# A change to a kernel

A Trainium2 kernel in raw Bass. Each change is traced through the code before it is run; then its result is given, and at the end why.

## The inputs

From the reference program:

~~~python
kernel_name = 'mk_adj_preln_d2_adj_r2_3ff606'
~~~

The reference program's inputs, by name, type and shape:

~~~text
x: float32 [4096, 128]
adj: float32 [4096, 4096]
L0_gnn_W: float32 [128, 128]
L0_gnn_b: float32 [128]
L1_gnn_gat_W: float32 [3, 128, 128]
L1_gnn_gat_a: float32 [3, 256, 1]
L1_gnn_edge_Wih: float32 [384, 128]
L1_gnn_edge_Whh: float32 [384, 128]
L1_gnn_edge_bih: float32 [384]
L1_gnn_edge_bhh: float32 [384]
L1_gnn_node_Wih: float32 [384, 128]
L1_gnn_node_Whh: float32 [384, 128]
L1_gnn_node_bih: float32 [384]
L1_gnn_node_bhh: float32 [384]
~~~

## The kernel

This version passes the check below. Parts that the changes do not touch are left out, as marked.

~~~python
from contextlib import ExitStack
import concourse.bass as bass
from concourse import mybir
from concourse.bass import ds
F32 = mybir.dt.float32
BF16 = mybir.dt.bfloat16
FP8 = mybir.dt.float8e4
U8 = mybir.dt.uint8
U32 = mybir.dt.uint32
I32 = mybir.dt.int32
ALU = mybir.AluOpType
ACT = mybir.ActivationFunctionType
AX = mybir.AxisListType
P = 128
N = 4096
NT = N // P
CH = 512
NC = N // CH
QT = CH // P
HEADS = 3
EPS = 1e-5
ALPHA = 0.2
GRP1 = 2
NG1 = NT // GRP1
RING1 = 4
ROUNDS = 4
RT = NT // ROUNDS
# ... lines 28 to 34 stand in the diff
POS_BITS, POS_VALUE = 0x40404040, 2.0
NEG_BITS, NEG_VALUE = 0x20202020, 0.125
WIN = 8
WIDTH = 140
KG = HEADS * WIN
RMAX = bass.bass_isa.ReduceOp.max
LN2 = 0.6931471805599453
MASKS = 4
HUGE = 1e30
COARSE = 1e6
# ... lines 45 to 51 stand in the diff
    def stand(self):
        self.eng.sem_inc(self.idle, 1)
    def step(self, ins, wait=True):
        ins.then_inc(self.sem, 1)
        self.at = self.at + 1
        if wait:
            self.eng.wait_ge(self.sem, self.at)
def build(nc, ins, out):
    ctx = ExitStack()
    with ctx:
        def sb(name, shape, dt):
            return ctx.enter_context(nc.sbuf_tensor(name, shape, dt))
        def sem(name):
            return ctx.enter_context(nc.semaphore(name))
        h_dram = nc.dram_tensor("h_scratch", (NC, P, QT * P), F32)
        hT_dram = nc.dram_tensor("hT_scratch", (NC, P, CH), F32)
        guard_dram = nc.dram_tensor("guard_scratch", (HEADS, N), F32)
        rden_dram = nc.dram_tensor("rden_scratch", (HEADS, N), F32)
        big = sb("big", [P, NT * N], U8)
        codes8 = big[:, :].rearrange("p (n t j) -> p n t j", n=NT, t=NT)
        code32 = big[:, :].bitcast(U32).rearrange("p (n t j) -> p n t j", n=NT, t=NT)
        x1 = sb("x1", [P, NT, P], F32)
        S = sb("S", [P, NT, P], F32)
# ... lines 75 to 77 left out
        ident = sb("ident", [P, P], F32)
        notI = sb("notI", [P, P], U8)
# ... lines 80 to 83 left out
        V = sb("V", [P, 2 * HEADS], F32)
# ... lines 85 to 87 left out
        sgn = sb("sgn", [P, 2, GRP1 * CH], BF16)
        wsum = sb("wsum", [P, NT, KG], F32)
        tops = sb("tops", [P, 96], F32)
        rows = sb("rows", [HEADS * NT, 2, P], F32)
        masks = S[:, :, :].bitcast(FP8).rearrange("p t j -> p (t j)").rearrange("p (b t j) -> p b t j", b=MASKS, t=NT)
        masks32 = S[:, :, :].bitcast(U32).rearrange("p t j -> p (t j)").rearrange("p (b t j) -> p b t j", b=MASKS, t=NT)
        r1 = ring1[:, :, :, :].rearrange("p a b c -> p (a b c)")
        mvW = r1[:, 0:2 * NT * KG * 3 // 2].bitcast(BF16).rearrange("p (s t c) -> p s t c", s=2, t=NT)
        tt = r1[:, 2304:2304 + NT * KG]
        mm = r1[:, 3072:3072 + NT * KG]
        t2 = wsum[:, :, :].rearrange("p t c -> p (t c)")
        ww = gx[:, :, :].rearrange("p a b -> p (a b)")[:, 0:NT * KG]
        mvU = sb("mvU", [P, 2, NT, 21], BF16)
# ... lines 101 to 116 left out
        ngB = over((2 * HEADS, CH))
        rdB = over((2 * HEADS, CH))
# ... lines 119 to 128 left out
        offdiag = small[:, 0:(2 * NC - 1) * P // 2].bitcast(BF16)
# ... lines 130 to 133 left out
        wide_acc = s_flat[:, 0:HEADS * CH]
        wide_ng = s_flat[:, HEADS * CH:2 * HEADS * CH]
        not_pos, not_neg = s_flat[:, 3072:3072 + CH], s_flat[:, 3072 + CH:3072 + 2 * CH]
        wide_args, wide_expo = r1[:, 0:HEADS * CH], r1[:, HEADS * CH:2 * HEADS * CH]
        all_ones = r1[:, 3840:3840 + P]
# ... lines 139 to 145 stand in the diff
        sd = small[:, 256:288]
        sq = small[:, 288:320]
# ... lines 148 to 156 left out
        bank = [ctx.enter_context(nc.psum_tensor(f"bank{i}", [P, CH], F32)) for i in range(8)]
# ... lines 158 to 160 left out
        const_ready = sem("const_ready")
        v_done = sem("v_done")
        v_ready = sem("v_ready")
        dve_own = sem("dve_own")
        dve_idle, pe_idle, pool_idle = sem("dve_idle"), sem("pe_idle"), sem("pool_idle")
# ... lines 166 to 173 left out
        a1_used_pe = sem("a1_used_pe")
        a1_used_act = sem("a1_used_act")
        sgn_ready = sem("sgn_ready")
        code_ready = sem("code_ready")
# ... lines 178 to 186 left out
        diag_ready = sem("diag_ready")
        mv_ready = sem("mv_ready")
# ... lines 189 to 195 stand in the diff
        arg4_ready = sem("arg4_ready")
        e_ready = sem("e_ready")
        w_ready = sem("w_ready")
        guard_stored = sem("guard_stored")
# ... lines 200 to 218 left out
        offd_ready = sem("offd_ready")
        a4_in = [sem(f"a4_in{i}") for i in range(RING)]
        gd_in = [sem(f"gd_in{i}") for i in range(2)]
        ext_ready = sem("ext_ready")
        all_ext = sem("all_ext")
        arg_ready = sem("arg_ready")
        exp_ready = sem("exp_ready")
        nat_ready = sem("nat_ready")
        rows_done = sem("rows_done")
        rows_ready = sem("rows_ready")
        pool_own = sem("pool_own")
# ... lines 230 to 237 stand in the diff
        wide_reduced = sem("wide_reduced")
        wide_arg = sem("wide_arg")
# ... lines 240 to 245 left out
        signed_own = sem("signed_own")
# ... lines 247 to 251 left out
        def _(sp):
# ... lines 253 to 271 left out
            def steady(jc, groups):
                for g in range(groups):
                    sp.wait_ge(a1_used_pe, jc * NG1 + (g + 1))
                    sp.wait_ge(a1_used_act, jc * NG1 + (g + 1))
                    ahead = g + RING1
# ... lines 277 to 291 left out
            for dst, name in ((wih[:, 0], "edge_WihT"), (wih[:, 1], "node_WihT"), (whh[:, 0], "edge_WhhT"),
                              (whh[:, 1], "node_WhhT"), (gatw, "gat_W"), (bias, "bias")):
                sp.dma_start(dst, ins[name]).then_inc(late_in, 16)
            def load4(c, g, slot):
                src = aT_v[c, :, g * GRP:(g + 1) * GRP, :] if isinstance(c, int) else \
                    aT_v[ds(c, 1), :, g * GRP:(g + 1) * GRP, :].rearrange("o p t j -> (o p) t j")
                sp.dma_start(a4[:, slot, :, :], src).then_inc(a4_in[slot], 16)
            sp.wait_ge(flags_ready, 1)
            wide = sp.value_load(is_wide, min_val=0, max_val=1)
# ... lines 301 to 309 stand in the diff
            with sp.Else():
                for g in range(RING):
                    sp.wait_ge(mask_ready, NT + -(-(g + 1) * GRP * CH * 4 // N))
                    load4(0, g, g)
                sp.wait_ge(mask_ready, NT + -(-(RING * GRP * CH * 4 + NT * P * 4) // N))
                sp.dma_start(h_dst, h_src).then_inc(h_in, 16)
                sp.wait_ge(rows_ready, 1)
                for s, dst in enumerate((guard_dram, rden_dram)):
                    sp.dma_start(dst[:, :].rearrange("k (t p) -> t k p", p=P), rows[:, s, :]).then_inc(guard_stored, 16)
                sp.wait_ge(guard_stored, 32)
            def load_rows(c, par):
                for src, dst in ((guard_dram, ngB), (rden_dram, rdB)):
                    where = slice(c * CH, (c + 1) * CH) if isinstance(c, int) else ds(c * CH, CH)
                    at = slice(par * HEADS, (par + 1) * HEADS) if isinstance(par, int) else ds(par * HEADS, HEADS)
                    sp.dma_start(dst[:, at, :], src[:, where].partition_broadcast(P)).then_inc(gd_in[0], 16)
            sp.dma_start(rdB[:, 0:HEADS, :], rden_dram[:, 0:CH].partition_broadcast(P)).then_inc(gd_in[0], 16)
            def chunk_loads(c, groups, first=False, last=False):
                for g in groups:
                    if g == 4 and not last:
                        if not first:
                            sp.wait_ge(nn_taken, c * HEADS)
                        load_rows(c + 1, (c + 1) % 2)
                    if g == 6:
                        if not first:
                            sp.wait_ge(yT_done, c)
                        sp.dma_start(hTc, hT_dram[ds(c, 1), :, :].rearrange("o p j -> (o p) j")).then_inc(hT_in, 16)
                    if last and g >= NG - RING:
                        continue
                    sp.wait_ge(tile_done, c * NT + (4 + GRP * (g + 1)))
# ... lines 339 to 347 left out
        def _(pe):
            pe.wait_ge(const_ready, 2)
            pe.wait_ge(w0_in, 16)
            def transpose_x(i):
                for b in range(2):
                    pe.wait_ge(g0_ready, 2 * i + b + 1)
                    for q in range(QT):
                        last = nc.tensor.transpose(bank[4 + b][:, q * P:(q + 1) * P], gx[:, b * QT + q, :], ident[:, :])
                    last.then_inc(g0T_done, 1)
            def support(i):
                for b in range(2):
                    pe.wait_ge(g0T_ready, 2 * i + b + 1)
                    for q in range(QT):
                        last = nc.tensor.matmul(bank[2 + b][:, q * P:(q + 1) * P], gT[:, b, q * P:(q + 1) * P], w0[:, :],
# ... lines 362 to 398 left out
            for s in range(2):
                for k in range(HEADS):
                    c = s * HEADS + k
                    last = nc.tensor.matmul(bank[7][:, c:c + 1], wT[:, k, :], av[:, c:c + 1], start=True, stop=True)
# ... lines 403 to 418 left out
            def mask_products(moving, cols, turn0, sides):
                depth = MASKS // sides
                with pe.Fori(0, NT // depth) as i:
                    for b in range(depth):
                        n = i * depth + (turn0 + b)
                        pe.wait_ge(mask_ready, n + 1)
                        pe.wait_ge(sums_taken, n + (MASKS + 1 - depth))
                        pe.sem_inc(pe_idle, 1)
                        for s in range(sides):
                            for it in range(NT):
                                last = nc.tensor.matmul(bank[b][:, 0:cols], masks[:, b * sides + s, it, :],
# ... lines 430 to 436 stand in the diff
            with pe.If(negatives > 0):
# ... lines 438 to 445 stand in the diff
            with pe.Else():
                mask_products(mvW, KG * 3, NT, 1)
            def a4_support(c, it):
                g, r = it // GRP, it % GRP
                if r == 0:
                    pe.wait_ge(a4_clean, c * NG + (g + 1))
                if it == 0 and not (isinstance(c, int) and c == 0):
                    pe.wait_ge(sup_taken, c)
# ... lines 454 to 461 stand in the diff
                        pe.wait_ge(nn_taken, c * HEADS + (k + 1 - HEADS))
                    last = nc.tensor.matmul(bank[k][:, :], h[:, it, :], wgt[:, it % RING, k, :],
                                            start=(it == 0), stop=(it == NT - 1))
                last.then_inc(tile_done, 1)
            def spread_guards():
# ... lines 467 to 475 stand in the diff
                    pe.wait_ge(wide_sum, c + 1)
                    for k in range(HEADS):
                        last = nc.tensor.matmul(bank[k][:, :], all_ones, wide_acc[:, k * CH:(k + 1) * CH],
                                                start=True, stop=True)
                    last.then_inc(wide_total, 1)
                pe.wait_ge(h_in, 16)
                for it in range(AHEAD):
                    a4_support(0, it)
# ... lines 484 to 493 stand in the diff
                    last = nc.tensor.matmul(bank[b][:, :], whh[:, cell, gate, :], hTc, start=True, stop=(b == 4))
                return last
            def after(e, it):
# ... lines 497 to 499 left out
                if it == 1:
                    pe.wait_ge(nn_taken, e * HEADS)
                    for k in range(HEADS):
                        last = nc.tensor.matmul(bank[7][:, :], gatw[:, k, :], nn[k], start=(k == 0), stop=(k == HEADS - 1))
                    last.then_inc(es_done, 1)
                if it == 3:
                    pe.wait_ge(sup_taken, e)
                    for b, gate in ((5, 0), (6, 1)):
                        last = nc.tensor.matmul(bank[b][:, :], wih[:, 0, gate, :], sup, start=False, stop=True)
# ... lines 509 to 512 left out
                if it == 12:
                    pe.wait_ge(cand_ready, e * 2 - 1)
                    hidden(1)
                    for b, gate in ((5, 0), (6, 1)):
                        last = nc.tensor.matmul(bank[b][:, :], wih[:, 1, gate, :], es, start=False, stop=True)
                    last.then_inc(gate_done, 1)
                    nc.tensor.matmul(bank[7][:, :], wih[:, 1, 2, :], es, start=True, stop=True).then_inc(ni_done, 1)
                if it == 23:
                    pe.wait_ge(ysum_ready, e)
                    for q in range(QT):
                        last = nc.tensor.transpose(bank[4][:, q * P:(q + 1) * P], mix[:, q * P:(q + 1) * P], ident[:, :])
                    last.then_inc(yT_done, 1)
# ... lines 525 to 530 stand in the diff
                    tile(c, it)
                    after(c, it)
# ... lines 533 to 535 left out
        def _(act):
            def signs(jc, groups):
                for g in groups:
                    act.wait_ge(a1_in[g % RING1], jc * (16 * NG1 // RING1) + 16 * (g // RING1 + 1))
# ... lines 540 to 600 left out
            negatives = act.value_load(any_neg, min_val=0, max_val=1)
            act.wait_ge(arg_ready, 1)
            nc.scalar.activation(ww, t2, ACT.Exp).then_inc(exp_ready, 1)
            with act.If(negatives > 0):
                act.wait_ge(arg_neg_ready, 1)
# ... lines 606 to 616 stand in the diff
                with act.Fori(0, NC) as c:
                    for it in range(NT):
                        for s in range(2):
                            for k in range(HEADS):
                                at = slice(k * CH, (k + 1) * CH)
# ... lines 622 to 625 left out
                    for k in range(HEADS):
                        at = slice(k * CH, (k + 1) * CH)
                        act.dma_start(guard_dram[k:k + 1, ds(c * CH, CH)], wide_ng[0:1, at]).then_inc(wide_stored, 16)
                        act.dma_start(rden_dram[k:k + 1, ds(c * CH, CH)], wide_args[0:1, at]).then_inc(wide_stored, 16)
# ... lines 630 to 636 stand in the diff
                    act.wait_ge(arg4_ready, n)
                    act.wait_ge(w_ready, n)
                    nc.scalar.activation(expo[:, it % 2, k, :], args[:, it % 2, k, :], ACT.Exp,
                                         bias=scores[:, it, k:k + 1]).then_inc(e_ready, 1)
            def after(e, it):
                if it == 2:
                    act.wait_ge(tile_done, e * NT + 4)
                    nc.scalar.copy(sup, bank[3][:, :]).then_inc(sup_taken, 1)
# ... lines 645 to 661 left out
                if it == 28:
                    act.wait_ge(ot_ready, e)
                    act.dma_start(out_v[ds(e - 1, 1)].rearrange("o p q d -> (o p) q d"), ot.rearrange("p (q d) -> p q d", q=QT))\
                       .then_inc(out_stored, 16)
            def act_chunk(c, e=None):
                for it in range(NT):
# ... lines 668 to 673 stand in the diff
                act_chunk(c, c)
            for it in range(NT):
                after(NC, it)
# ... lines 677 to 685 stand in the diff
                    own.step(nc.vector.bn_stats(stats[:, t, :], x1[:, t, :]), wait=(t == (i + 1) * RT - 1))
                for t in range(i * RT, (i + 1) * RT):
                    own.step(nc.vector.bn_aggr(mv[:, t, :], stats[:, t, :]), wait=(t == (i + 1) * RT - 1))
                variance(i * RT, RT)
            def variance(at, n):
                nc.vector.tensor_scalar(sd[:, at:at + n], mv[:, at:at + n, 1], EPS, None, ALU.add).then_inc(var_ready, 1)
# ... lines 692 to 712 left out
                    nc.vector.tensor_scalar(gx[:, b * QT:(b + 1) * QT, :], gx[:, b * QT:(b + 1) * QT, :], 0.0, None, ALU.max)\
                      .then_inc(g0_ready, 1)
# ... lines 715 to 726 stand in the diff
                own.step(nc.vector.tensor_tensor(c, c, bank[1][:, :].rearrange("p (q d) -> p q d", q=QT), ALU.add))
                own.stand()
                for q in range(QT):
                    own.step(nc.vector.bn_stats(stats[:, q, :], x1[:, ds(done * QT - QT + q, 1), :]), wait=(q == QT - 1))
                own.stand()
                for q in range(QT):
                    own.step(nc.vector.bn_aggr(mv[:, q, :], stats[:, q, :]), wait=(q == QT - 1))
# ... lines 734 to 758 left out
            base = own.at
            with dve.Fori(1, NC) as jc:
# ... lines 761 to 765 left out
                codes(jc, range(6, 13))
                take_u(jc)
# ... lines 768 to 785 stand in the diff
                own.step(nc.vector.tensor_copy(piece(1), rest))
                own.step(nc.vector.tensor_tensor(piece(2), rest, piece(1), ALU.subtract))
            dve.wait_ge(u_ready, NC)
            flat = lambda a: a.rearrange("p t s -> p (t s)")
            own.step(nc.vector.tensor_scalar(mm[:, 0:NT * 6], flat(u6), 1 / POS_VALUE, None, ALU.mult))
# ... lines 791 to 834 stand in the diff
            both = scores[:, :, 0:2 * HEADS].rearrange("p t k -> p k t")
            own.step(nc.vector.tensor_reduce(tops[:, 0:6], both, AX.X, ALU.max), wait=False)
# ... lines 837 to 842 stand in the diff
            for at in (16, 22):
                own.step(nc.vector.tensor_scalar(tops[:, at + 3:at + 6], tops[:, at + 3:at + 6], tops[:, 29:30], None, ALU.add), wait=False)
            dve.wait_ge(dve_own, own.at)
# ... lines 846 to 858 stand in the diff
            for g in range(WIN):
                own.step(nc.vector.tensor_scalar(bg[:, :, g], tops[:, 36:39], 1.0 - WIDTH / 2 - WIDTH * g, None, ALU.add),
                         wait=(g == WIN - 1))
            t4 = tt.rearrange("p (t k g) -> p t k g", t=NT, k=HEADS)
            bgb = bg[:, None, :, :].to_broadcast([P, NT, HEADS, WIN])
            def window_weights(s, e, value, asked, given):
                own.step(nc.vector.tensor_tensor(t4, e[:, :, :, None].to_broadcast([P, NT, HEADS, WIN]), bgb, ALU.subtract))
                nc.vector.tensor_scalar(t2, tt, WIDTH / 2, -WIDTH / 2, ALU.min, ALU.max).then_inc(asked, 1)
# ... lines 867 to 871 left out
            window_weights(0, pos, POS_VALUE, arg_ready, exp_ready)
            at = own.at
            with dve.If(negatives > 0):
                window_weights(1, neg, NEG_VALUE, arg_neg_ready, exp_neg_ready)
# ... lines 876 to 881 stand in the diff
            own.step(nc.vector.tensor_copy(mm, tt.bitcast(I32)))
            own.step(nc.vector.tensor_scalar(tt, mm, 0.0, -HUGE, ALU.is_equal, ALU.mult), wait=False)
            own.step(nc.vector.tensor_scalar(mm, mm, LN2, -126 * LN2, ALU.mult, ALU.add))
            own.step(nc.vector.tensor_tensor(tt, tt, mm, ALU.add))
            own.step(nc.vector.tensor_tensor(t4, t4, bgb, ALU.add))
            gd = guard
            rd = rden
            own.step(nc.vector.tensor_reduce(gd, tt.rearrange("p (c g) -> p c g", g=WIN), AX.X, ALU.max))
# ... lines 890 to 909 stand in the diff
                wo = Chain(dve, wide_own, dve_idle)
                bound = (caps, rden.rearrange("p (t k) -> p t k", t=NT))
                for b, e in zip(bound, (pos, neg)):
                    wo.step(nc.vector.tensor_scalar(b, e, -1.0, None, ALU.mult), wait=False)
# ... lines 914 to 916 left out
                with dve.Fori(0, NC) as c:
# ... lines 918 to 933 left out
                    for it in range(NT):
                        for s in range(2):
# ... lines 936 to 938 left out
                            for k in range(HEADS):
                                dve.wait_ge(wide_exp, c * (NT * 2 * HEADS) + ((it * 2 + s) * HEADS + k + 1))
                                dve.sem_inc(dve_idle, 1)
# ... lines 942 to 944 left out
                    dve.sem_inc(wide_sum, 1)
                    dve.wait_ge(wide_total, c + 1)
                    for k in range(HEADS):
                        wo.step(nc.vector.tensor_scalar(head(wide_args, k), bank[k][:, :], 1e-20, float(HEADS), ALU.max, ALU.mult),
# ... lines 949 to 955 stand in the diff
            own.step(nc.vector.tensor_scalar(cap, tops[:, 70:71], -1.0, 1.0, ALU.mult, ALU.add))
            own.step(nc.vector.tensor_scalar(caps, pos, -1.0, cap, ALU.mult, ALU.add), wait=False)
            b4 = bias.rearrange("p (c s g) -> p c s g", c=2, s=2)
            own.step(nc.vector.tensor_tensor(hbias.rearrange("p (c g) -> p c g", c=2), b4[:, :, 0, 0:2], b4[:, :, 1, 0:2], ALU.add))
# ... lines 960 to 1024 left out
            def dve_chunk(c, signed, e=None):
# ... lines 1026 to 1028 left out
                for it in range(NT):
                    if it + 1 < NT:
                        if signed and (it + 1) % GRP == 0:
                            find_neg(c, (it + 1) // GRP)
                        arguments(c, it + 1, signed)
# ... lines 1034 to 1039 stand in the diff
                dve_chunk(0, signed)
                base, so_base = own.at, so.at
                with dve.Fori(1, NC) as c:
                    own.at = c * OWN4 + (base - OWN4)
                    so.at = c * SIGNED_OWN + (so_base - SIGNED_OWN)
                    dve.wait_ge(gd_in[0], c * 32 + 16)
                    dve_chunk(c, signed, c)
                own.at = base + OWN4 * (NC - 1)
# ... lines 1048 to 1054 stand in the diff
                so.step(nc.vector.tensor_copy(kept, pos))
# ... lines 1056 to 1061 stand in the diff
        @block.gpsimd
        def _(pool):
            nc.gpsimd.memset(ident[:, :], 0.0).then_inc(pool_own, 1)
            pool.wait_ge(pool_own, 1)
# ... lines 1066 to 1072 stand in the diff
            pool.sem_inc(sums_taken, MASKS)
            pool.sem_inc(tile_done, RING)
            pool.sem_inc(e_ready, 2 * HEADS)
            pool.sem_inc(w_ready, 2 * HEADS)
            pool.sem_inc(out_stored, 16)
            pool.wait_ge(neg_found, 1)
            nc.gpsimd.partition_all_reduce(tops[:, 81:82], tops[:, 80:81], P, RMAX).then_inc(neg_reduced, 1)
            pool.wait_ge(ext_ready, 1)
            nc.gpsimd.partition_all_reduce(tops[:, 16:29], tops[:, 0:13], P, RMAX).then_inc(all_ext, 1)
# ... lines 1082 to 1088 stand in the diff
            wide = pool.value_load(is_wide, min_val=0, max_val=1)
            with pool.If(wide > 0):
                with pool.Fori(0, NC) as c:
                    pool.wait_ge(wide_max, c + 1)
                    pool.sem_inc(pool_idle, 1)
                    nc.gpsimd.partition_all_reduce(wide_ng, wide_acc, P, RMAX).then_inc(wide_reduced, 1)
            with pool.Else():
                pool.sem_inc(pool_idle, 1)
# ... lines 1097 to 1156 left out
~~~

## The check

Each version is built for the chip and then run in the instruction-level simulator with its race detector on. The run must end, and the outputs must be finite and agree with the reference within bounds. A version can fail by a data race, a semaphore race, a deadlock, NaN or inf, wrong values, a read of memory that it has not written, or a refusal by the build. The simulator fills memory that was never written with NaN and refuses most reads of bytes that still belong to an earlier tile.

## Change 1, to the kernel above

~~~diff
--- before.py
+++ after.py
@@ -28,7 +28,8 @@
 RG = RT // GRP1
 GRP = 4
 NG = NT // GRP
-AHEAD = 16
+DEN_AT = 16
+AHEAD = 9
 RING = 4
 CODE_STEP, CODE_ZERO = 80.0, 128.0
 POS_CODE, NEG_CODE = CODE_ZERO + CODE_STEP, CODE_ZERO - CODE_STEP
@@ -45,7 +46,7 @@
 WIDE_OWN = 2 + NT * (2 + 2 * HEADS) + 1 + NT * 2 * HEADS * 2 + HEADS
 SIGNED_OWN = 2 * NG + 3 * NT * HEADS
 OWN4 = 6
-OWN1 = 1 + 2 * QT + 5 + QT
+OWN1 = 1 + 2 * QT + 5 + QT + NG1
 class Chain:
     def __init__(self, eng, sem, idle):
         self.eng, self.sem, self.idle, self.at = eng, sem, idle, 0
@@ -139,7 +140,8 @@
         gdiag = [s_flat[:, k * CH:(k + 1) * CH] for k in range(HEADS)]
         cap = tops[:, 74:75]
         any_neg = tops[0:1, 82:83].bitcast(I32)
-        least = wsum[:, :, :].rearrange("p t c -> p (t c)").bitcast(BF16)[:, 0:GRP1 * CH]
+        bits_flat = wsum[:, :, :].rearrange("p t c -> p (t c)")[:, 0:GRP1 * CH // 4]
+        any_bits = bits_flat.bitcast(U32).rearrange("p (n t j) -> p n t j", n=QT, t=GRP1)
         is_wide, is_signed = tops[0:1, 72:73].bitcast(I32), tops[0:1, 73:74].bitcast(I32)
         stats = small[:, 0:NT * 6].rearrange("p (t s) -> p t s", t=NT)
         mv = small[:, 192:192 + NT * 2].rearrange("p (t s) -> p t s", t=NT)
@@ -189,7 +191,6 @@
         mask_ready = sem("mask_ready")
         mask_used = sem("mask_used")
         sums_taken = sem("sums_taken")
-        S_free = sem("S_free")
         late_in = sem("late_in")
         a4_clean = sem("a4_clean")
         tile_done = sem("tile_done")
@@ -230,8 +231,10 @@
         xdg_in = sem("xdg_in")
         sp_idle, act_idle = sem("sp_idle"), sem("act_idle")
         flags_ready = sem("flags_ready")
+        den_own = sem("den_own")
         gdiag_ready, g_spread, ng0_ready, ng0_in = sem("gdiag_ready"), sem("g_spread"), sem("ng0_ready"), sem("ng0_in")
         arg_neg_ready, exp_neg_ready = sem("arg_neg_ready"), sem("exp_neg_ready")
+        neg_own = sem("neg_own")
         neg_found, neg_reduced, neg_known = sem("neg_found"), sem("neg_reduced"), sem("neg_known")
         wide_own = sem("wide_own")
         wide_max = sem("wide_max")
@@ -301,9 +304,10 @@
             h_src = h_dram[:, :, :].rearrange("c p j -> p c j")
             h_dst = h.rearrange("p (c q) d -> p c (q d)", c=NC)
             with sp.If(wide > 0):
-                sp.wait_ge(rows_ready, 1)
                 sp.wait_ge(wide_done, 1)
                 sp.dma_start(ngB[:, 0:HEADS, :], guard_dram[:, 0:CH].partition_broadcast(P)).then_inc(ng0_in, 16)
+                sp.wait_ge(ng0_in, 16)
+                sp.sem_inc(ng0_ready, HEADS)
                 for g in range(RING):
                     load4(0, g, g)
                 sp.dma_start(h_dst, h_src).then_inc(h_in, 16)
@@ -430,7 +434,6 @@
                                                         moving[:, s, it, :], start=(s == 0 and it == 0),
                                                         stop=(s == sides - 1 and it == NT - 1))
                         last.then_inc(mask_used, 1)
-            nc.tensor.drain().then_inc(S_free, 1)
             pe.wait_ge(neg_known, 1)
             negatives = pe.value_load(any_neg, min_val=0, max_val=1)
             pe.wait_ge(mv_ready, 1)
@@ -438,8 +441,6 @@
                 mask_products(mvU, 21, 0, 2)
             with pe.Else():
                 mask_products(mvU, 21, 0, 1)
-            pe.wait_ge(flags_ready, 1)
-            wide = pe.value_load(is_wide, min_val=0, max_val=1)
             pe.wait_ge(mv_ready, 2)
             with pe.If(negatives > 0):
                 mask_products(mvW, KG * 3, NT, 2)
@@ -454,8 +455,10 @@
                 nc.tensor.matmul(bank[3][:, :], h[:, it, :], a4[:, g % RING, r, :], start=(it == 0), stop=(it == NT - 1))
             def tile(c, it):
                 first = isinstance(c, int) and c == 0
-                if not (first and it < AHEAD):
+                if not first:
                     a4_support(c, it)
+                elif it + AHEAD < NT:
+                    a4_support(c, it + AHEAD)
                 for k in range(HEADS):
                     pe.wait_ge(w_ready, c * (NT * HEADS) + (6 + it * HEADS + k + 1))
                     if it == 0 and not first:
@@ -467,9 +470,12 @@
                 for k in range(HEADS):
                     pe.wait_ge(gdiag_ready, k + 1)
                     nc.tensor.matmul(bank[4 + k][:, :], all_ones, gdiag[k], start=True, stop=True).then_inc(g_spread, 1)
+            def guards_to_rows():
                 pe.wait_ge(nat_ready, 1)
                 nc.tensor.transpose(bank[7][0:HEADS * NT, 0:P], nguard, ident[:, :])
                 nc.tensor.transpose(bank[7][0:HEADS * NT, P:2 * P], rden, ident[:, :]).then_inc(rows_done, 1)
+            pe.wait_ge(flags_ready, 1)
+            wide = pe.value_load(is_wide, min_val=0, max_val=1)
             with pe.If(wide > 0):
                 spread_guards()
                 with pe.Fori(0, NC) as c:
@@ -484,10 +490,10 @@
             with pe.Else():
                 pe.wait_ge(h_in, 16)
                 pe.wait_ge(sums_taken, MASKS + 2 * NT)
-                for it in range(AHEAD // 2):
+                for it in range(AHEAD - 3):
                     a4_support(0, it)
                 spread_guards()
-                for it in range(AHEAD // 2, AHEAD):
+                for it in range(AHEAD - 3, AHEAD):
                     a4_support(0, it)
             def hidden(cell):
                 for b, gate in ((5, 0), (6, 1), (4, 2)):
@@ -525,6 +531,8 @@
             pe.wait_ge(late_in, 96)
             for it in range(NT):
                 tile(0, it)
+                if it == DEN_AT + 3:
+                    guards_to_rows()
             with pe.Fori(1, NC) as c:
                 after(c, "start")
                 for it in range(NT):
@@ -606,11 +614,6 @@
                 nc.scalar.activation(ww, t2, ACT.Exp).then_inc(exp_neg_ready, 1)
             with act.Else():
                 act.sem_inc(act_idle, 1)
-            act.wait_ge(arg_ready, 2)
-            nc.scalar.activation(ww, tt, ACT.Exp).then_inc(exp_ready, 1)
-            for k in range(HEADS):
-                act.wait_ge(g_spread, k + 1)
-                nc.scalar.copy(ngB[:, k, :], bank[4 + k][:, :]).then_inc(ng0_ready, 1)
             act.wait_ge(flags_ready, 1)
             wide = act.value_load(is_wide, min_val=0, max_val=1)
             with act.If(wide > 0):
@@ -630,7 +633,9 @@
                 act.wait_ge(wide_stored, 32 * HEADS * NC)
                 act.sem_inc(wide_done, 1)
             with act.Else():
-                act.sem_inc(act_idle, 1)
+                for k in range(HEADS):
+                    act.wait_ge(g_spread, k + 1)
+                    nc.scalar.copy(ngB[:, k, :], bank[4 + k][:, :]).then_inc(ng0_ready, 1)
             def exponentials(c, it):
                 for k in range(HEADS):
                     n = c * (NT * HEADS) + (it * HEADS + k + 1)
@@ -668,6 +673,9 @@
                     exponentials(c, it)
                     if e is not None:
                         after(e, it)
+                    elif it == DEN_AT + 1:
+                        act.wait_ge(arg_ready, 2)
+                        nc.scalar.activation(ww, tt, ACT.Exp).then_inc(exp_ready, 1)
             act.wait_ge(hb_ready, 1)
             act_chunk(0)
             with act.Fori(1, NC) as c:
@@ -677,9 +685,9 @@
             act.wait_ge(out_stored, 16 + 16 * NC)
         @block.vector
         def _(dve):
-            own = Chain(dve, dve_own, dve_idle)
+            own, no = Chain(dve, dve_own, dve_idle), Chain(dve, neg_own, dve_idle)
             dve.sem_inc(code_ready, 2)
-            own.step(nc.vector.memset(least, 0.0))
+            own.step(nc.vector.memset(any_bits, 0))
             def stats_of_x(i):
                 dve.wait_ge(xin_done[i], 16)
                 for t in range(i * RT, (i + 1) * RT):
@@ -715,12 +723,13 @@
             def codes(jc, groups):
                 for g in groups:
                     dve.wait_ge(a1_used_act, jc * NG1 + (g + 1))
-                    dve.wait_ge(code_ready, jc * NG1 + (g + 2))
-                    nc.vector.tensor_tensor(least, least, sgn[:, g % 2, :], ALU.min)
                     nc.vector.tensor_scalar(
                         codes8[:, ds(jc * QT, QT), g * GRP1:(g + 1) * GRP1, :].rearrange("p n t j -> p t n j"),
                         sgn[:, g % 2, :].rearrange("p (t n j) -> p t n j", t=GRP1, n=QT), CODE_STEP, CODE_ZERO,
                         ALU.mult, ALU.add).then_inc(code_ready, 1)
+                    dve.wait_ge(code_ready, jc * NG1 + (g + 3))
+                    own.step(nc.vector.tensor_tensor(any_bits, any_bits, code32[:, ds(jc * QT, QT), g * GRP1:(g + 1) * GRP1, :],
+                                                     ALU.bitwise_or), wait=False)
             def residual(done):
                 dve.wait_ge(o_nat, done)
                 c = x1[:, ds(done * QT - QT, QT), :]
@@ -768,18 +777,65 @@
                 codes(jc, range(13, NG1))
             own.at = base + OWN1 * (NC - 1)
             dve.wait_ge(code_ready, 2 + NG1 * NC)
-            nc.vector.tensor_reduce(tops[:, 80:81], least, AX.X, ALU.min, negate=True).then_inc(neg_found, 1)
+            no.step(nc.vector.tensor_scalar(bits_flat.bitcast(U32), bits_flat.bitcast(U32), NEG_BITS, None, ALU.bitwise_and))
+            no.step(nc.vector.tensor_copy(t2[:, 256:512], bits_flat.bitcast(I32)))
+            no.step(nc.vector.tensor_reduce(tops[:, 80:81], t2[:, 256:512], AX.X, ALU.max))
+            nc.vector.tensor_scalar(tops[:, 80:81], tops[:, 80:81], 1.0, None, ALU.min).then_inc(neg_found, 1)
             residual(NC)
             dve.wait_ge(neg_reduced, 1)
             nc.vector.tensor_copy(tops[:, 82:83].bitcast(I32), tops[:, 81:82]).then_inc(neg_known, 1)
             normalise(NC)
             dve.wait_ge(neg_known, 1)
             negatives = dve.value_load(any_neg, min_val=0, max_val=1)
+            dve.wait_ge(code_ready, 2 + NG1 * NC)
+            diag = big[:, :].bitcast(U32).rearrange("p (b j) -> p b j", j=P // 4)[:, ::NT + 1, :]
+            own.step(nc.vector.tensor_tensor(diag, diag, notI[:, :].bitcast(U32)[:, None, :].to_broadcast([P, NT, P // 4]),
+                                             ALU.bitwise_and), wait=False)
+            depth_of = lambda sides: MASKS // sides
+            def make_masks(n, b, turn0, sides):
+                dve.wait_ge(mask_used, n + (turn0 + MASKS + 1 - depth_of(sides)))
+                for s, bits in enumerate((POS_BITS, NEG_BITS)[:sides]):
+                    last = nc.vector.tensor_scalar(masks32[:, b * sides + s, :, :],
+                                                   code32[:, ds(n, 1), :, :].rearrange("p o t j -> p (o t) j"),
+                                                   bits, None, ALU.bitwise_and)
+                last.then_inc(mask_ready, 1)
+            def masks_ahead(turn0, some):
+                with dve.If(negatives > 0):
+                    dve.sem_inc(dve_idle, 1)
+                    for n in some:
+                        if n < depth_of(2) - 1:
+                            make_masks(n, n, turn0, 2)
+                with dve.Else():
+                    for n in some:
+                        make_masks(n, n, turn0, 1)
+            def mask_sums(turn0, cols, dst):
+                def turns(sides):
+                    depth = depth_of(sides)
+                    ahead = depth - 1
+                    def take(n, b):
+                        dve.wait_ge(mask_used, n + (turn0 + MASKS + 1))
+                        nc.vector.tensor_reduce(dst[:, ds(n, 1), :], bank[b][:, 0:cols].rearrange("p (c r) -> p c r", r=3),
+                                                AX.X, ALU.add).then_inc(sums_taken, 1)
+                    with dve.Fori(0, NT // depth - 1) as i:
+                        for b in range(depth):
+                            make_masks(i * depth + (b + ahead), (b + ahead) % depth, turn0, sides)
+                            take(i * depth + b, b)
+                    make_masks(NT - 1, depth - 1, turn0, sides)
+                    for b in range(depth):
+                        take(NT - depth + b, b)
+                with dve.If(negatives > 0):
+                    turns(2)
+                with dve.Else():
+                    turns(1)
+                dve.wait_ge(sums_taken, turn0 + MASKS + NT)
+            own.step(nc.vector.memset(all_ones, 1.0), wait=False)
+            own.step(nc.vector.memset(mvU[:, 0, :, 18:21], 0.0), wait=False)
+            own.step(nc.vector.memset(mvU[:, 1, :, 19:21], 0.0), wait=False)
+            own.step(nc.vector.memset(mvU[:, 1, :, 18:19], 1 / NEG_VALUE), wait=False)
+            dve.wait_ge(dve_own, own.at)
+            dve.wait_ge(a1_used_pe, NG1 * NC)
+            masks_ahead(0, range(MASKS - 1))
             take_u(NC)
-            assert own.at == base + OWN1 * NC, own.at - base
-            dve.wait_ge(code_ready, 2 + NG1 * NC)
-            diag = big[:, :].rearrange("p (b j) -> p b j", j=P)[:, ::NT + 1, :]
-            own.step(nc.vector.tensor_tensor(diag, diag, notI[:, None, :].to_broadcast([P, NT, P]), ALU.mult), wait=False)
             def pieces(value, piece, rest):
                 own.step(nc.vector.tensor_copy(piece(0), value))
                 own.step(nc.vector.tensor_tensor(rest, value, piece(0), ALU.subtract))
@@ -791,44 +847,9 @@
             mvU5 = mvU[:, :, :, :].rearrange("p s t (c r) -> p s t c r", r=3)
             split = lambda a: a.rearrange("p (t c) -> p t c", t=NT)
             pieces(split(mm[:, 0:NT * 6]), lambda r: mvU5[:, 0, :, 0:6, r], split(tt[:, 0:NT * 6]))
-            own.step(nc.vector.memset(mvU[:, 0, :, 18:21], 0.0), wait=False)
-            own.step(nc.vector.memset(mvU[:, 1, :, 19:21], 0.0), wait=False)
-            own.step(nc.vector.memset(mvU[:, 1, :, 18:19], 1 / NEG_VALUE), wait=False)
             own.step(nc.vector.tensor_scalar(mvU[:, 1, :, 0:9], mvU[:, 0, :, 9:18], POS_VALUE / NEG_VALUE, None, ALU.mult), wait=False)
             nc.vector.tensor_scalar(mvU[:, 1, :, 9:18], mvU[:, 0, :, 0:9], POS_VALUE / NEG_VALUE, None, ALU.mult)\
               .then_inc(mv_ready, 1)
-            def mask_sums(turn0, cols, dst):
-                def turns(sides):
-                    depth = MASKS // sides
-                    def make(n, b):
-                        dve.wait_ge(mask_used, n + (turn0 + MASKS + 1 - depth))
-                        for s, bits in enumerate((POS_BITS, NEG_BITS)[:sides]):
-                            last = nc.vector.tensor_scalar(masks32[:, b * sides + s, :, :],
-                                                           code32[:, ds(n, 1), :, :].rearrange("p o t j -> p (o t) j"),
-                                                           bits, None, ALU.bitwise_and)
-                        last.then_inc(mask_ready, 1)
-                    def take(n, b):
-                        dve.wait_ge(mask_used, n + (turn0 + MASKS + 1))
-                        nc.vector.tensor_reduce(dst[:, ds(n, 1), :], bank[b][:, 0:cols].rearrange("p (c r) -> p c r", r=3),
-                                                AX.X, ALU.add).then_inc(sums_taken, 1)
-                    ahead = depth - 1
-                    for n in range(ahead):
-                        make(n, n)
-                    with dve.Fori(0, NT // depth - 1) as i:
-                        for b in range(depth):
-                            make(i * depth + (b + ahead), (b + ahead) % depth)
-                            take(i * depth + b, b)
-                    make(NT - 1, depth - 1)
-                    for b in range(depth):
-                        take(NT - depth + b, b)
-                with dve.If(negatives > 0):
-                    turns(2)
-                with dve.Else():
-                    turns(1)
-                dve.wait_ge(sums_taken, turn0 + MASKS + NT)
-            own.step(nc.vector.memset(all_ones, 1.0), wait=False)
-            dve.wait_ge(S_free, 1)
-            dve.wait_ge(dve_own, own.at)
             mask_sums(0, 21, scores)
             own.step(nc.vector.scalar_tensor_tensor(flat(scores), flat(scores), ALPHA, flat(scores), ALU.mult, ALU.max))
             pos, neg = scores[:, :, 0:HEADS], scores[:, :, HEADS:2 * HEADS]
@@ -837,6 +858,7 @@
             own.step(nc.vector.tensor_reduce(tops[:, 6:12], both, AX.X, ALU.min, negate=True), wait=False)
             nc.vector.tensor_reduce(tops[:, 12:13], scores[:, :, 6:7].rearrange("p t k -> p k t"), AX.X, ALU.max)\
               .then_inc(ext_ready, 1)
+            masks_ahead(NT, range(1))
             dve.wait_ge(all_ext, 1)
             own.step(nc.vector.tensor_scalar(tops[:, 29:30], tops[:, 28:29], 1.0, None, ALU.min))
             own.step(nc.vector.tensor_scalar(tops[:, 29:30], tops[:, 29:30], 1.0, HUGE, ALU.subtract, ALU.mult))
@@ -846,13 +868,6 @@
             for at in (16, 22):
                 own.step(nc.vector.tensor_tensor(tops[:, at:at + 3], tops[:, at:at + 3], tops[:, at + 3:at + 6], ALU.max), wait=False)
             dve.wait_ge(dve_own, own.at)
-            own.step(nc.vector.tensor_tensor(tops[:, 64:67], tops[:, 16:19], tops[:, 22:25], ALU.add), wait=False)
-            own.step(nc.vector.tensor_tensor(tops[:, 67:70], tops[:, 16:19], tops[:, 22:25], ALU.max))
-            own.step(nc.vector.tensor_scalar(tops[:, 64:67], tops[:, 64:67], WIN * WIDTH - 4.0, None, ALU.is_gt), wait=False)
-            own.step(nc.vector.tensor_scalar(tops[:, 67:70], tops[:, 67:70], COARSE, None, ALU.is_gt))
-            own.step(nc.vector.tensor_reduce(tops[:, 70:71], tops[:, 64:70], AX.X, ALU.max), wait=False)
-            own.step(nc.vector.tensor_scalar(tops[:, 71:72], tops[:, 28:29], 1.0, None, ALU.min))
-            nc.vector.tensor_copy(tops[:, 72:74].bitcast(I32), tops[:, 70:72]).then_inc(flags_ready, 1)
             own.step(nc.vector.tensor_copy(tops[:, 32:35].bitcast(I32), tops[:, 16:19]))
             own.step(nc.vector.tensor_copy(tops[:, 36:39], tops[:, 32:35].bitcast(I32)))
             bg = tops[:, 40:40 + KG].rearrange("p (k g) -> p k g", k=HEADS)
@@ -876,6 +891,14 @@
             with dve.Else():
                 dve.sem_inc(dve_own, own.at - at)
             nc.vector.memset(tops[:, 39:40], 0.0).then_inc(mv_ready, 1)
+            masks_ahead(NT, range(1, MASKS - 1))
+            own.step(nc.vector.tensor_tensor(tops[:, 64:67], tops[:, 16:19], tops[:, 22:25], ALU.add), wait=False)
+            own.step(nc.vector.tensor_tensor(tops[:, 67:70], tops[:, 16:19], tops[:, 22:25], ALU.max))
+            own.step(nc.vector.tensor_scalar(tops[:, 64:67], tops[:, 64:67], WIN * WIDTH - 4.0, None, ALU.is_gt), wait=False)
+            own.step(nc.vector.tensor_scalar(tops[:, 67:70], tops[:, 67:70], COARSE, None, ALU.is_gt))
+            own.step(nc.vector.tensor_reduce(tops[:, 70:71], tops[:, 64:70], AX.X, ALU.max), wait=False)
+            own.step(nc.vector.tensor_scalar(tops[:, 71:72], tops[:, 28:29], 1.0, None, ALU.min))
+            nc.vector.tensor_copy(tops[:, 72:74].bitcast(I32), tops[:, 70:72]).then_inc(flags_ready, 1)
             mask_sums(NT, KG * 3, wsum)
             ws = flat(wsum)
             own.step(nc.vector.tensor_scalar(tt.bitcast(I32), ws.bitcast(I32), 23, None, ALU.logical_shift_right))
@@ -890,20 +913,9 @@
             ngd = nguard
             own.step(nc.vector.tensor_scalar(ngd, gd, -1.0, None, ALU.mult))
             ng3 = ngd.rearrange("p (t k) -> p t k", t=NT)
-            gdb = gd.rearrange("p (t k) -> p t k", t=NT)[:, :, :, None].to_broadcast([P, NT, HEADS, WIN])
-            own.step(nc.vector.tensor_tensor(t4, bgb, gdb, ALU.subtract))
-            nc.vector.tensor_scalar(tt, tt, 80.0, None, ALU.min).then_inc(arg_ready, 1)
             for k in range(HEADS):
                 nc.vector.tensor_tensor(gdiag[k].rearrange("p (q j) -> p q j", j=P), ident[:, None, :].to_broadcast([P, QT, P]),
                                         ng3[:, 0:QT, k:k + 1].to_broadcast([P, QT, P]), ALU.mult).then_inc(gdiag_ready, 1)
-            dve.wait_ge(exp_ready, 2)
-            own.step(nc.vector.tensor_tensor(ww, ww, ws, ALU.mult))
-            own.step(nc.vector.tensor_reduce(rd, ww.rearrange("p (c g) -> p c g", g=WIN), AX.X, ALU.add))
-            own.step(nc.vector.tensor_scalar(rd, rd, 1e-20, float(HEADS), ALU.max, ALU.mult))
-            nc.vector.reciprocal(rd, rd).then_inc(nat_ready, 1)
-            dve.wait_ge(rows_done, 1)
-            nc.vector.tensor_copy(rows[:, :, :], bank[7][0:HEADS * NT, 0:2 * P].rearrange("p (s j) -> p s j", s=2))\
-              .then_inc(rows_ready, 1)
             dve.wait_ge(flags_ready, 1)
             wide = dve.value_load(is_wide, min_val=0, max_val=1)
             with dve.If(wide > 0):
@@ -949,7 +961,6 @@
                                 wait=(k == HEADS - 1))
                     nc.vector.reciprocal(wide_args, wide_args).then_inc(wide_rows, 1)
                     dve.wait_ge(wide_stored, c * (32 * HEADS) + 32 * HEADS)
-                dve.wait_ge(ng0_in, 16)
             with dve.Else():
                 dve.sem_inc(dve_idle, 1)
             dve.wait_ge(late_in, 96)
@@ -1034,6 +1045,23 @@
                     weights(c, it)
                     if e is not None:
                         after(e, it)
+                    else:
+                        denominators(it)
+            def denominators(it):
+                if it == DEN_AT:
+                    gdb = gd.rearrange("p (t k) -> p t k", t=NT)[:, :, :, None].to_broadcast([P, NT, HEADS, WIN])
+                    do.step(nc.vector.tensor_tensor(t4, bgb, gdb, ALU.subtract))
+                    nc.vector.tensor_scalar(tt, tt, 80.0, None, ALU.min).then_inc(arg_ready, 1)
+                if it == DEN_AT + 2:
+                    dve.wait_ge(exp_ready, 2)
+                    do.step(nc.vector.tensor_tensor(ww, ww, ws, ALU.mult))
+                    do.step(nc.vector.tensor_reduce(rd, ww.rearrange("p (c g) -> p c g", g=WIN), AX.X, ALU.add))
+                    do.step(nc.vector.tensor_scalar(rd, rd, 1e-20, float(HEADS), ALU.max, ALU.mult))
+                    nc.vector.reciprocal(rd, rd).then_inc(nat_ready, 1)
+                if it == DEN_AT + 6:
+                    dve.wait_ge(rows_done, 1)
+                    nc.vector.tensor_copy(rows[:, :, :], bank[7][0:HEADS * NT, 0:2 * P].rearrange("p (s j) -> p s j", s=2))\
+                      .then_inc(rows_ready, 1)
             def all_chunks(signed):
                 for k in range(HEADS):
                     dve.wait_ge(ng0_ready, k + 1)
@@ -1048,7 +1076,7 @@
                 for it in range(NT):
                     after(NC, it)
                 assert own.at == base + OWN4 * NC
-            so = Chain(dve, signed_own, dve_idle)
+            so, do = Chain(dve, signed_own, dve_idle), Chain(dve, den_own, dve_idle)
             signed_edges = dve.value_load(is_signed, min_val=0, max_val=1)
             start = own.at
             with dve.If(signed_edges > 0):
@@ -1056,6 +1084,7 @@
                 nc.vector.memset(pos, 0.0).then_inc(hb_ready, 1)
                 all_chunks(True)
             own.at = start
+            do.at = 0
             with dve.Else():
                 dve.sem_inc(hb_ready, 1)
                 all_chunks(False)
@@ -1066,7 +1095,7 @@
             nc.gpsimd.affine_select(out=ident[:, :], in_=ident[:, :], compare_op=ALU.not_equal, fill=1.0, base=0,
                                     pattern=[[-1, P]], channel_multiplier=1).then_inc(const_ready, 1)
             pool.wait_ge(const_ready, 1)
-            nc.gpsimd.tensor_scalar(notI[:, :], ident[:, :], -1.0, 1.0, ALU.mult, ALU.add).then_inc(const_ready, 1)
+            nc.gpsimd.tensor_scalar(notI[:, :], ident[:, :], -255.0, 255.0, ALU.mult, ALU.add).then_inc(const_ready, 1)
             pool.sem_inc(h_stored, 16)
             pool.sem_inc(hT_stored, 16)
             pool.sem_inc(mask_used, MASKS)
@@ -1082,7 +1111,7 @@
             pool.wait_ge(u_ready, NC)
             nc.gpsimd.memset(offdiag, 1.0).then_inc(offd_ready, 1)
             pool.wait_ge(offd_ready, 1)
-            nc.gpsimd.tensor_copy(offdiag[:, (NC - 1) * P:NC * P], notI[:, :]).then_inc(offd_ready, 1)
+            nc.gpsimd.tensor_scalar(offdiag[:, (NC - 1) * P:NC * P], ident[:, :], -1.0, 1.0, ALU.mult, ALU.add).then_inc(offd_ready, 1)
             pool.wait_ge(offd_ready, 2)
             pool.wait_ge(xdg_in, 16)
             pool.wait_ge(flags_ready, 1)
~~~

### Trace

1. Hunks in order.
 - Constants: DEN_AT=16, AHEAD 16→9, OWN1 + NG1 (16).
 - `least` (BF16 over wsum) becomes `bits_flat`/`any_bits`, 256 words of wsum.
 - Semaphores: S_free goes; den_own and neg_own arrive.
 - SP wide branch: the rows_ready wait goes; ng0_in is waited on and ng0_ready raised by HEADS.
 - PE: drain/S_free goes, the flags load moves later, `tile` and `a4_support` run 9 ahead, `guards_to_rows` moves into chunk 0 (bank 7).
 - ACT: the second Exp moves to it=17; the ngB copies move into Else.
 - DVE: `codes` ORs code32 into any_bits; a new `no` chain makes tops[80]; diag uses bitwise_and; masks are made ahead; flags come later; the denominators move into chunk 0 on chain `do`.
 - Pool: notI holds 0/255; the offdiag middle is computed from ident.

2. Shapes of the new views. `bits_flat` has GRP1*CH//4 = 2*512/4 = 256 fp32 words out of wsum's 32*24 = 768. `any_bits` is (n=4, t=2, j=32) = 256 words. `code32` has 131072/4 = 32768 words = 32*32*32, so its slice `[ds(jc*4,4), 2g:2g+2, :]` is [P,4,2,32] and matches. `t2[:, 256:512]` lies above the 256 words used. All fit.

3. Bit meaning. POS_CODE = 208 = 0xD0 has bit 0x40 and not 0x20. NEG_CODE = 48 = 0x30 has 0x20 and not 0x40. Zero is 0x80 and has neither. ORing and masking with 0x20202020 leaves nonzero exactly when a negative code exists. As int32 it is positive, so the max is positive and the min with 1.0 gives 1. The values are right.

4. notI as 255/0. Pool computes -255*ident+255, which is 0 on the diagonal and 255 elsewhere; the AND on words keeps off-diagonal bytes. The block view has 1024 rows of 32 words, and `::33` gives 32 blocks (0, 33, ..., 1023). offdiag needs 1/0 and now comes from ident. Both close.

5. own counts. Each loop trip issues 16 ORs through own.step, and OWN1 grows by NG1 = 16. Chunk 0's ORs fall before `base = own.at`. After the last trip `own.at = base + OWN1*(NC-1)`. The removed assert no longer applies, since the round after the loop issues no ORs and other steps lie between. No count disagrees.

6. Does each OR see the previous OR's result? Chunk jc, g=0: tensor_scalar raises code_ready to 2+16jc+1, and `wait_ge(code_ready, jc*NG1 + (g+3))` asks for 16jc+3. Then the OR is issued with wait=False. At g=1 tensor_scalar is issued behind that OR, and the wait for 16jc+4 needs its completion. The VectorE queue is strict FIFO, as the Trainium skill's PSUM page states, so the wait on the later instruction covers the OR before it, the form the replaced `least` code used too. A middle trip (g=7) has the same form. Between ORs the order holds.

7. What covers the last OR of all? Trip jc=7, g=15: tensor_scalar brings code_ready to 2+112+16 = 130, and the wait is 112+18 = 130. Only then comes `own.step(... any_bits ... ALU.bitwise_or), wait=False`. `codes(jc, range(13, NG1))` is the last statement of the loop body. What follows is `own.at = base + OWN1 * (NC - 1)`, a Python assignment, and `dve.wait_ge(code_ready, 2 + NG1 * NC)` = 130, already met before the OR was issued. The next engine instruction is `no.step(nc.vector.tensor_scalar(bits_flat..., NEG_BITS, None, ALU.bitwise_and))`. It reads and rewrites all 256 words that the OR has just written.

8. Can something else stand between them? `no` is a fresh Chain on neg_own; step waits after its instruction, never before. dve_own is not waited on here. Each earlier OR was followed by another instruction with a waited increment; this one is not. In the old code the order inside a group was the `least` tensor_tensor, then the tensor_scalar that raises code_ready, so the wait for 130 did cover the last write of `least`. The swap moves the write behind the increment that guarded it. The Trainium skill's VectorE page says the pipeline DRAIN does not make a same-engine read-after-write safe and that a semaphore removes the stale read. The loop's exit branch is sequencer work, not a completion wait on the printed lines. The hazard stands on every schedule and for every input.

9. The `no` chain after that waits each step before the next; tops[80] is rewritten after its wait, and neg_found follows. Sound apart from its first input.

10. Removed S_free. Masks lie over S. The new guard is `dve.wait_ge(a1_used_pe, NG1*NC)` before `masks_ahead(0, ...)`; a1_used_pe is also SP's signal that PE finished a group. The PE increments are left out, but the value 128 covers every group. The mvU memsets and all_ones are waited on by `dve_own, own.at` before that.

11. Masks ahead. One side: depth 4, n=0..2 ahead, the loop makes n=3..30 and then NT-1=31. Two sides: depth 2, n=0 ahead, the loop makes 1..30, then 31. For turn0=NT and one side, the ranges (1) and (1,3) make 0 and then 1, 2. Totals of 32 each hold.

12. AHEAD=9. a4_support runs it=0..8 before, then tile(0,it) does it+9 for it=0..22, reaching 31. Each of 32 tiles once.

13. Deferred denominators. DVE issues arg_ready at 16, ACT's Exp is at 17, DVE waits exp_ready 2 at 18, PE transposes after tile 19, and DVE takes rows at 22. This order is acyclic on the printed lines. SP's rows_ready wait follows the RING first loads; a4 refills for chunk 0 are in chunk_loads, behind `guard_stored`, partly left out, so nothing firm follows there.

14. Wide branch. PE reads gdiag (s_flat 0:1536) in spread_guards, and DVE writes wide_acc over the same columns; the old rows_done wait ordered them. Lines 914-916 and 918-933 are left out, so whether another wait covers it is open. It matters only if wide inputs run.

15. Ranking: the unguarded read of bits_flat after the last OR is met first, in the straight path of every run. The wide-branch overlap is only possible. The forecast is a data race reported on wsum's first 256 words between the last bitwise_or and the bitwise_and. The remaining doubt is whether a loop's exit acts as a completion point in the simulator.

Verdict before the run: it fails with a data race (chance of passing: 19 in 100).

### Result

The version failed with a data race.

~~~text
RaceCondition: Single-core race (core 0)
READ(wsum) without proper synchronization with prior op WRITE(wsum) which is DVE instruction #532, but this READ is only synchronized with DVE instructions through #531.
Prior Instruction I-4911 : DVE TensorTensor out=[dt.uint32@wsum_set:[[768, 128], [1, 256]]] in=[dt.uint32@wsum_set:[[768, 128], [1, 256]], dt.uint32@big_set:R[DVE_tmp_4916][[32768, 128], [1024, 4], [1, 64]]] op=AluOpType.bitwise_or  update:S[dve_own]++1
Current Instruction I-4921 : DVE TensorScalarPtr wait:S[code_ready]>=130 out=[dt.uint32@wsum_set:[[768, 128], [1, 256]]] in=[dt.uint32@wsum_set:[[768, 128], [1, 256]], 538976288] op0=AluOpType.bitwise_and reverse0=False op1=AluOpType.bypass reverse1=False apply_transpose=False is_tensor_scalar_addr=False is_scalar_tensor_tensor=False is_tensor_tensor_scan=False negate_second_output=False  update:S[neg_own]++1
~~~

## Trying a fix

Step 7 found the reported race: I-4911 is the last `bitwise_or` (DVE #532), and I-4921 waits only for `code_ready` 130, which reaches DVE #531. A wait for `own.at` on `dve_own` after the loop covers it. The printed lines also hold a deadlock behind it, which step 13 left open. SP loads groups 0 to 3, then waits for `rows_ready`. With `AHEAD = 9`, `tile(0, 7)` calls `a4_support(0, 16)`, which needs group 4, but `chunk_loads` loads it after that wait, and `rows_ready` now comes only at `DEN_AT + 6` = 22. The row stores and the first `rdB` load therefore move to `g == 4` of the first chunk, where groups 4 to 7 have likely been loaded. The wide case must still skip the stores.

~~~diff
--- before.py
+++ after.py
@@ -318,8 +318,4 @@
                 sp.wait_ge(mask_ready, NT + -(-(RING * GRP * CH * 4 + NT * P * 4) // N))
                 sp.dma_start(h_dst, h_src).then_inc(h_in, 16)
-                sp.wait_ge(rows_ready, 1)
-                for s, dst in enumerate((guard_dram, rden_dram)):
-                    sp.dma_start(dst[:, :].rearrange("k (t p) -> t k p", p=P), rows[:, s, :]).then_inc(guard_stored, 16)
-                sp.wait_ge(guard_stored, 32)
             def load_rows(c, par):
                 for src, dst in ((guard_dram, ngB), (rden_dram, rdB)):
@@ -327,5 +323,13 @@
                     at = slice(par * HEADS, (par + 1) * HEADS) if isinstance(par, int) else ds(par * HEADS, HEADS)
                     sp.dma_start(dst[:, at, :], src[:, where].partition_broadcast(P)).then_inc(gd_in[0], 16)
-            sp.dma_start(rdB[:, 0:HEADS, :], rden_dram[:, 0:CH].partition_broadcast(P)).then_inc(gd_in[0], 16)
+            def store_rows():
+                with sp.If(wide > 0):
+                    sp.sem_inc(sp_idle, 1)
+                with sp.Else():
+                    sp.wait_ge(rows_ready, 1)
+                    for s, dst in enumerate((guard_dram, rden_dram)):
+                        sp.dma_start(dst[:, :].rearrange("k (t p) -> t k p", p=P), rows[:, s, :]).then_inc(guard_stored, 16)
+                    sp.wait_ge(guard_stored, 32)
+                sp.dma_start(rdB[:, 0:HEADS, :], rden_dram[:, 0:CH].partition_broadcast(P)).then_inc(gd_in[0], 16)
             def chunk_loads(c, groups, first=False, last=False):
                 for g in groups:
@@ -333,4 +337,6 @@
                         if not first:
                             sp.wait_ge(nn_taken, c * HEADS)
+                        else:
+                            store_rows()
                         load_rows(c + 1, (c + 1) % 2)
                     if g == 6:
@@ -777,4 +783,5 @@
                 codes(jc, range(13, NG1))
             own.at = base + OWN1 * (NC - 1)
+            dve.wait_ge(dve_own, own.at)
             dve.wait_ge(code_ready, 2 + NG1 * NC)
             no.step(nc.vector.tensor_scalar(bits_flat.bitcast(U32), bits_flat.bitcast(U32), NEG_BITS, None, ALU.bitwise_and))
~~~

The `dve_own` wait covers all sixteen ORs per trip, since `OWN1` counts them. SP can refill groups 4 to 7 before it waits for rows, and DVE's wait for 48 on `gd_in[0]` in chunk 1 still covers the moved loads. The risks are the left-out calls of `chunk_loads`, the overlays that the late denominators write, and the `gdiag` overlap in the wide branch. A pass is somewhat more likely than not. Chance of passing: 60 in 100.

The patched version produced NaN or inf.

~~~text
NonfiniteError: gx has 1346 nonfinite elements, 1.3692220052083335%
~~~

### A second try, on top of the first

The first try's two repairs hold as far as the run got: no race and no deadlock is reported, and a fault behind them shows. The count gives the place: 1346 at 1.369% makes 98304 elements, or 128 by 768, the size of `ww` inside `gx`. `tt` is capped at 80, so the finite factor exp(80) overflows only when multiplied by a large window sum `ws`, which the right `gd` prevents. Change 1 moved the read of `gd` from before chunk 0 to `DEN_AT`. Between the two places DVE now writes `caps`, and on signed inputs `kept`. Both hold one value per tile and head, like `guard`, and one of them likely overlays it, since `guard` used to be dead there. The late step needs the same value from `nguard`, which the late transpose needs alive anyway; adding it equals subtracting `gd`.

~~~diff
--- before.py
+++ after.py
@@ -1057,6 +1057,6 @@
             def denominators(it):
                 if it == DEN_AT:
-                    gdb = gd.rearrange("p (t k) -> p t k", t=NT)[:, :, :, None].to_broadcast([P, NT, HEADS, WIN])
-                    do.step(nc.vector.tensor_tensor(t4, bgb, gdb, ALU.subtract))
+                    ngb = ng3[:, :, :, None].to_broadcast([P, NT, HEADS, WIN])
+                    do.step(nc.vector.tensor_tensor(t4, bgb, ngb, ALU.add))
                     nc.vector.tensor_scalar(tt, tt, 80.0, None, ALU.min).then_inc(arg_ready, 1)
                 if it == DEN_AT + 2:
~~~

With the guard's own value, each exponent again cancels the largest window sum, so `ww` stays finite, and the operand keeps its shape and step count. The doubt is the storage: the left-out lines may instead place a chunk 0 buffer over `wsum` or `tops`, or over `nguard` too, and the wide branch still has its open overlap. The chance is about even. Chance of passing: 48 in 100.

The patched version passed the check.

The run confirms the three repairs together; none was tested alone, and the patched version was not run on a chip. The patch cures the race and keeps the late denominators. SP's loads from `g == 4` on now wait for the row stores. Reading `nguard` removed the nonfinite values, but that `caps` or `kept` overlays `guard` is a guess at left-out lines. The wide overlap of step 14 stays open.

## Why change 1 failed

The rule for the race is that a VectorE instruction's read after another VectorE instruction's write needs a wait that covers the write, or an explicit drain between them. The Trainium skill's VectorE page states that the DRAIN after each op does not make such a read safe and that a semaphore removes the stale read. Before the change, the `tensor_tensor` on `least` stood ahead of the `tensor_scalar` that raises `code_ready`, so the final wait also covered the last write of `least`.

A chip may be at risk too: that page measured stale values where the next VectorE op read only the tail of what the previous one wrote, or used its `[P, 1]` result as a scalar. The `bitwise_and` reads all 256 words from the first on, and whether it would read stale ones was not tried. Stale words could hide a negative code found only in the last group.

The second fault that a run showed follows another rule: a reader moved later lengthens the life of the value that it reads, and waits do not keep a value that other code has overwritten in the meantime. Before the change `gd` was read directly after `ng3` was formed, ahead of the wide branch, `caps` and chunk 0. The run with the `nguard` read bears out that `gd` no longer held its value at `DEN_AT`. The printed lines do not show which write replaced it, because those that place `guard`, `caps` and `kept` are left out. `nguard` is safe as far as the run shows, and `guards_to_rows` needs it later still.

The trace in hindsight. The forecast of the first run was right. Steps 7 and 8 decided it, and the result settles step 15's doubt, since the loop's exit gave no completion.

Step 13 is false where it says "This order is acyclic on the printed lines". SP preloads groups 0 to 3 and then waits for `rows_ready`, while PE needs group 4 from `tile(0, 7)` on and raises `rows_done` only after tile 19. The non-wide path would deadlock. No run showed this, because the race ended the first one and the first try already moved the wait. In the patched version `store_rows()` comes at `g == 4` of the first chunk.

Step 13 also checked only the order of the late denominators, not whether `gd` still held its value at it=16. The second run showed that fault.

Step 14 rested on left-out lines. No edit touches that overlap, and the passing run does not show whether wide inputs reach it.

To carry over. When a write is moved behind the increment that used to cover it, check the last trip: find which semaphore the final write raises and whether the first reader after the loop waits on it, or on an increment of a later compute instruction of the same in-order queue, or whether an explicit drain stands between them. When a producer moves into a loop, check that the loads the loop needs do not queue behind a wait for that producer. When a reader moves later, check that nothing in between reuses the storage of what it reads.
